# A change to a kernel

A Trainium2 kernel in raw Bass. Each change is traced through the code before it is run; then its result is given, and at the end why.

## The inputs

From the reference program:

~~~python
kernel_name = 'mk_seq_preln_d1_jaxref_r8_34f60e'
_drawn_inputs = setup_inputs
def setup_inputs(seed: int=0):
    np.random.seed(seed)
    _w = jnp.asarray
    def _L0_attn_setup():
        import jax, jax.numpy as jnp
        import numpy as np
        EPS = 1e-05
        NUM_HEADS = 16
        FEATURE_DIM = 16
        CHUNK = 64
        def _phi(x):
            f = x.shape[-1]
            return (x[..., :, None] * x[..., None, :]).reshape(*x.shape[:-1], f * f)
        key = jax.random.key(seed)
        ks = jax.random.split(key, 5)
        b, l, d = (4, 256, 128)
        h, f = (NUM_HEADS, FEATURE_DIM)
        hd = d // h
        scale = 0.02
        return {'hidden_states': jax.random.normal(ks[0], (b, l, d), jnp.float32), 'Wq': jax.random.normal(ks[1], (d, h * f), jnp.float32) * scale, 'Wk': jax.random.normal(ks[2], (d, h * f), jnp.float32) * scale, 'Wv': jax.random.normal(ks[3], (d, h * hd), jnp.float32) * scale, 'Wo': jax.random.normal(ks[4], (h * hd, d), jnp.float32) * scale}
    _L0_attn_in = _L0_attn_setup()
    def _L0_ffn_setup():
        import jax, jax.numpy as jnp
        import numpy as np
        B, S, D, E, K = (4, 256, 128, 8, 2)
        H = 4 * D
        key = jax.random.key(seed)
        ks = jax.random.split(key, 4)
        sc = lambda n: 1.0 / np.sqrt(n)
        return {'x': jax.random.normal(ks[0], (B, S, D), jnp.float32), 'gate_w': jax.random.normal(ks[1], (D, E), jnp.float32) * sc(D), 'gate_b': jnp.zeros((E,), jnp.float32), 'w1': jax.random.normal(ks[2], (E, D, H), jnp.float32) * sc(D), 'b1': jnp.zeros((E, H), jnp.float32), 'w2': jax.random.normal(ks[3], (E, H, D), jnp.float32) * sc(H), 'b2': jnp.zeros((E, D), jnp.float32)}
    _L0_ffn_in = _L0_ffn_setup()
    _d = {'L0_attn_hidden_states': _L0_attn_in['hidden_states'], 'L0_attn_Wq': _L0_attn_in['Wq'], 'L0_attn_Wk': _L0_attn_in['Wk'], 'L0_attn_Wv': _L0_attn_in['Wv'], 'L0_attn_Wo': _L0_attn_in['Wo'], 'L0_ffn_gate_w': _L0_ffn_in['gate_w'], 'L0_ffn_gate_b': _L0_ffn_in['gate_b'], 'L0_ffn_w1': _L0_ffn_in['w1'], 'L0_ffn_b1': _L0_ffn_in['b1'], 'L0_ffn_w2': _L0_ffn_in['w2'], 'L0_ffn_b2': _L0_ffn_in['b2']}
    _x0 = _d['L0_attn_hidden_states']
    _d['L0_attn_hidden_states'] = jax.random.normal(jax.random.fold_in(jax.random.key(seed), 1), (16, 256, 128), dtype=_x0.dtype)
    del _x0
    return _d
def setup_inputs(seed=0):
    import zlib
    import numpy as np
    out = dict(_drawn_inputs(seed))
    spreads = {'L0_ffn_gate_b': (0.0, 0.1), 'L0_ffn_b1': (0.0, 0.1), 'L0_ffn_b2': (0.0, 0.1)}
    factors = {}
    for name, (base, spread) in spreads.items():
        noise = np.random.default_rng([zlib.crc32(name.encode()), seed]).standard_normal(out[name].shape)
        drawn = base * np.exp(spread * noise) if base else spread * noise
        out[name] = jnp.asarray(drawn.astype(out[name].dtype))
    for name, factor in factors.items():
        out[name] = (out[name] * factor).astype(out[name].dtype)
    return out
~~~

## The kernel

This version passes the check below. Parts that the changes do not touch are left out, as marked.

~~~python
import math
import numpy as np
import concourse.bass as bass
from concourse import mybir
from contextlib import ExitStack
def after(engine, semaphore, count):
    if not (isinstance(count, int) and count <= 0):
        engine.wait_ge(semaphore, count)
def attention_moe_kernel(nc, x, Wq, Wk, Wv, Wo, gate_w, gate_b, w1, b1, w2, b2, out):
    fp32 = mybir.dt.float32
    bf16 = mybir.dt.bfloat16
    i32 = mybir.dt.int32
# ... lines 13 to 15 left out
    NB, L, D = x.shape
    P = 128
    NTK = L // P
    H, F, HD = 16, 16, 8
    E, _, FF = w1.shape
    FC = FF // P
# ... lines 22 to 25 left out
    Q_SCALE = float(F) ** -0.5
    HG = P // F
    NG = H // HG
    STRIP = 32
    SUB = 16
    GH = P // STRIP
    CH = P // 2
    NK = L // CH
    PLACE = [(c - 1) % NK for c in range(NK)]
# ... lines 35 to 38 left out
    PAIR = 2
    NP = NB // PAIR
    PT = PAIR * NTK
    DE = D + E
    VW = D // 2 + E
    ROWW = D + 3
    MEAN, FACTOR, IDCOL = D, D + 1, D + 2
# ... lines 46 to 50 left out
    EARLY = NP - 2
# ... lines 52 to 60 left out
    with ctx:
        def sb(name, shape, dt=fp32):
            return ctx.enter_context(nc.sbuf_tensor(name, shape, dt))
        def sem(name):
            return ctx.enter_context(nc.semaphore(name))
# ... lines 66 to 81 left out
        before = sb("before", [P, P], bf16)
        ones = sb("ones", [P, P], bf16)
        minus_half = sb("minus_half", [P, PAIR, NTK])
# ... lines 85 to 89 left out
        base = sb("base", [P, E])
# ... lines 91 to 95 left out
        powers = sb("powers", [1, PACK])
        rows = sb("rows", [P, NB, NTK, ROWW])
        stats1 = sb("stats1", [P, NB, NTK, 6])
        mv1 = sb("mv1", [P, NB, NTK, 2])
# ... lines 100 to 112 stand in the diff
        oT = sb("oT", [P, L])
        stats2 = sb("stats2", [P, NB, NTK, 6])
        ve2 = sb("ve2", [P, NB, NTK])
        rstd2 = sb("rstd2", [P, NB, NTK])
        raw_x = sb("raw_x", [P, NB, NTK, E])
        raw = sb("raw", [P, NB, NTK, E])
        scaled = sb("scaled", [P, PT, E])
        logit = sb("logit", [P, PT, E])
        top = sb("top", [P, PT])
        shifted = sb("shifted", [P, PT, E])
        expo = sb("expo", [P, PT, E])
        esum = sb("esum", [P, PT])
        rsum = sb("rsum", [P, PT])
        score = sb("score", [P, PT, E])
        gap = sb("gap", [P, PT, E, E])
        ahead = sb("ahead", [P, PT, E, E])
        rank = sb("rank", [P, PT, E])
        best = sb("best", [P, PT, E])
        key = sb("key", [P, PT, E])
        chosen = sb("chosen", [P, PT])
        onehot = sb("onehot", [P, PT + PT + 1, E], bf16)
        place = sb("place", [P, PT, E])
        picked = sb("picked", [P, 2, PT, E])
        taken = sb("taken", [P, 2, PT])
        slot_i = sb("slot_i", [P, NB, NTK], i32)
# ... lines 138 to 146 left out
        xr = [sb(f"xr{i}", [P, ROWW]) for i in range(XR)]
        xw = [sb(f"xw{i}", [P, D]) for i in range(2)]
        xwT = [sb(f"xwT{i}", [P, P]) for i in range(XWT)]
        hT = [sb(f"hT{i}", [P, FF]) for i in range(HT)]
# ... lines 151 to 161 stand in the diff
        gate_w_at = wv_sb[:, 0, D // 2:VW]
        up_bank = [[sc[:, 0, :], sc[:, 1, :]], [sc[:, 2, :], sc[:, 3, :]]]
        xw_bank = p6[:, :]
        down_bank = [av[:, :], p5[:, :]]
# ... lines 166 to 170 left out
        bias_in = sem("bias_in")
# ... lines 172 to 177 left out
        gate_made = sem("gate_made")
        x_in = [sem(f"x_in{b}") for b in range(NB)]
        ln1_step = sem("ln1_step")
        ln1_stats = sem("ln1_stats")
# ... lines 182 to 187 stand in the diff
        k_done = sem("k_done")
        half_q = sem("half_q")
        half_k = sem("half_k")
        half_q_ready = sem("half_q_ready")
        half_k_ready = [sem(f"half_k_ready{r}") for r in range(2)]
        q_ready = sem("q_ready")
        k_ready = [sem(f"k_ready{r}") for r in range(2)]
        v_done = sem("v_done")
        v_ready = sem("v_ready")
        raw_ready = sem("raw_ready")
# ... lines 198 to 205 left out
        x2_ready = sem("x2_ready")
# ... lines 207 to 216 left out
        counts_read = sem("counts_read")
# ... lines 218 to 238 left out
        CORE, LATE, TAIL, LOGITS, CHOICE, SEND = 1, 2, 3, 4, 5, 5
        PERIODS = range(-1, NB + CORE)
        def of(p, lag):
            return p - lag if 0 <= p - lag < NB else None
        def pair_of(p, lag):
            return (p - lag) // PAIR if 0 <= p - lag < NB and (p - lag) % PAIR == 0 else None
        def ln1_count(b):
            return b + 1 if b < PAIR else b // PAIR + PAIR
# ... lines 247 to 273 left out
        def _(sp):
            def load_x(b):
                sp.dma_start(rows[:, b, :, 0:D], x[b].rearrange("(j p) d -> p j d", p=P)).then_inc(x_in[b], 16)
# ... lines 277 to 281 left out
            sp.dma_start(wo_sb[:, 0:D], Wo).then_inc(wo_in, 16)
            sp.dma_start(wv_sb[:, :, 0:D // 2], Wv.rearrange("p (r w) -> p r w", r=2)).then_inc(wv_in, 16)
            for b in range(2, 6):
                load_x(b)
            sp.dma_start(gb_sb[:, :], gate_b.partition_broadcast(P)).then_inc(bias_in, 16)
# ... lines 287 to 311 left out
            sp.wait_ge(rows_out[0], 16 * EARLY * PT)
# ... lines 313 to 326 left out
            sp.wait_ge(rows_out[1], 16 * (NP - EARLY) * PT)
# ... lines 328 to 339 left out
        def _(act):
            def copy_gate():
                act.wait_ge(gate_step, 1)
                nc.scalar.copy(wv_sb[:, :, D // 2:VW], centred.unsqueeze(1).broadcast_to([P, 2, E])).then_inc(gate_made, 1)
            def square(b, u):
                act.wait_ge(scored, NU * b + u + 1)
                after(act, av_done, b - 1 if u < 2 else b)
                nc.scalar.activation(unit(b, u)[:, :, :], sc[:, :, 0:WIDTH[u]], ACT.Square,
                                     scale=Q_SCALE).then_inc(squared, 1)
            def exponent(k):
                act.wait_ge(shifted_ready, k + 1)
                after(act, onehot_ready, k)
                nc.scalar.activation(expo[:, :, :], shifted[:, :, :], ACT.Exp).then_inc(expo_ready, 1)
            def copy_xnT(b):
                act.wait_ge(tn_done, b + 1)
                after(act, v_done, b - 1)
                nc.scalar.copy(xnT[b % 2][:, :], p6[:, 0:L]).then_inc(xnT_ready, 1)
            def copy_q(b):
                act.wait_ge(q_done, b + 1)
                after(act, scored, NU * (b - 1))
                nc.scalar.copy(q_sb[b % 2][:, :], p6[:, :]).then_inc(q_ready, 1)
            def part_k(b):
                act.wait_ge(k_done, b + 1)
# ... lines 363 to 368 stand in the diff
                for r in range(2):
                    half = slice(CH * r, CH * (r + 1))
                    ins = nc.scalar.copy(v_ext[b % 2][half, :, :, SUB * r:SUB * r + HD],
                                         values[half, :, 0:D // 2].rearrange("p c (x d) -> p c x d", d=HD))
                ins.then_inc(v_ready, 1)
            def half_keys(h, done, ready):
                act.wait_ge(done, 1)
                nc.scalar.activation(k_sb[0][:, h:h + 1, :, 0, :], by_chunk(first_k[h]), ACT.Copy,
                                     scale=parity[:, 0:1]).then_inc(ready, 1)
            copy_gate()
            copy_xnT(0)
            act.wait_ge(dve_const, 2)
            half_keys(0, half_k, half_k_ready[0])
            def first_period():
                square(0, 0)
                copy_xnT(1)
                act.wait_ge(q_ready, 1)
                half_keys(1, k_done, k_ready[0])
                square(0, 1)
                act.wait_ge(dve_const, 5)
# ... lines 389 to 397 stand in the diff
                if core is None:
                    continue
                if core == 0:
# ... lines 401 to 417 stand in the diff
                act.wait_ge(xwt_done, t + 1)
                after(act, up_done, t - XWT + 1)
                nc.scalar.copy(xwT[t % XWT][:, :], xw_bank[:, 0:P]).then_inc(xwT_ready, 1)
            def normalise(t):
                act.wait_ge(xr_in[t % XR], 16 * (t // XR + 1))
                after(act, xwt_done, t - 1)
                nc.scalar.activation(xw[t % 2][:, :], xr[t % XR][:, 0:D], ACT.Identity, bias=xr[t % XR][:, MEAN:MEAN + 1],
                                     scale=xr[t % XR][:, FACTOR:FACTOR + 1]).then_inc(xw_ready, 1)
            def relu_low(t, e):
                act.wait_ge(up_done, t + 1)
                after(act, down_done, t - HT + 1)
                for c in range(FC // 2):
                    ins = nc.scalar.activation(hT[t % HT][:, c * P:(c + 1) * P], up_bank[t % 2][0][:, c * P:(c + 1) * P],
                                               ACT.Relu, bias=b1_sb[:, bass.ds(e * FC + c, 1)])
# ... lines 432 to 452 left out
        def _(pool):
# ... lines 454 to 460 left out
            nc.gpsimd.iota(parity_i[:, :], pattern=[[0, 1]], base=0, channel_multiplier=1).then_inc(pool_step, 1)
            pool.wait_ge(pool_step, 1)
            nc.gpsimd.affine_select(out=ident[:, :], in_=ident[:, :], compare_op=ALU.not_equal, fill=1.0,
                                    base=0, pattern=[[-1, P]], channel_multiplier=1).then_inc(pool_step, 1)
            nc.gpsimd.affine_select(out=before[:, :], in_=before[:, :], compare_op=ALU.is_gt, fill=0.0,
                                    base=0, pattern=[[1, P]], channel_multiplier=-1)
            nc.gpsimd.affine_select(out=triangle[:, :], in_=triangle[:, :], compare_op=ALU.is_ge, fill=0.0,
                                    base=0, pattern=[[1, P]], channel_multiplier=-1)
            nc.gpsimd.affine_select(out=ties[:, :, :], in_=ties[:, :, :], compare_op=ALU.is_gt, fill=TINY,
                                    base=0, pattern=[[1, E], [-1, E]], channel_multiplier=0)
            nc.gpsimd.iota(number1_i[:, :], pattern=[[1, E]], base=1, channel_multiplier=0)
            nc.gpsimd.iota(tile_i[:, :], pattern=[[1, WIDE]], base=0, channel_multiplier=0).then_inc(pool_step, 1)
# ... lines 473 to 475 left out
            def mask(b, u):
# ... lines 477 to 480 left out
                nc.gpsimd.tensor_tensor(own, own, not_after(own), ALU.mult).then_inc(masked, 1)
            def norm1_root(n, at):
                pool.wait_ge(ln1_stats, n)
                nc.gpsimd.tensor_scalar_add(ve1[:, at, :], mv1[:, at, :, 1], LN_EPS).then_inc(ln1_var, 1)
                pool.wait_ge(ln1_var, n)
                nc.gpsimd.tensor_tensor(rstd1[:, at, :], ve1[:, at, :], minus_half[:, 0:at.stop - at.start, :],
                                        ALU.pow).then_inc(ln1_rstd, 1)
            def norm2_root(k):
                pool.wait_ge(ln2_stats, PAIR * k + PAIR)
                nc.gpsimd.tensor_scalar_add(of_pair(ve2, k), of_pair(rows, k)[:, :, :, FACTOR],
                                            LN_EPS).then_inc(ln2_var, 1)
                pool.wait_ge(ln2_var, k + 1)
                nc.gpsimd.tensor_tensor(of_pair(rstd2, k), of_pair(ve2, k), minus_half[:, :, :],
                                        ALU.pow).then_inc(ln2_rstd, 1)
            def scatter(b):
                pool.wait_ge(slots_ready, b // PAIR + 1)
# ... lines 497 to 500 left out
                for j in range(NTK):
                    nc.gpsimd.indirect_dma_start(
                        out=region, out_offset=bass.IndirectOffsetOnAxis(ap=slot_i[:, b, j:j + 1], axis=0),
                        in_=rows[:, b, j, :], in_offset=None).then_inc(rows_out[b // (PAIR * EARLY)], 16)
            nc.gpsimd.memset(pad_rows[:, :, :], 0.0)
            nc.gpsimd.iota(rows[:, :, 0, IDCOL].bitcast(i32), pattern=[[L, NB]], base=CH, channel_multiplier=1)
            nc.gpsimd.iota(rows[0:CH, :, 1, IDCOL].bitcast(i32), pattern=[[L, NB]], base=L - CH,
                           channel_multiplier=1).then_inc(pool_step, 1)
            pool.wait_ge(pool_step, 4)
            nc.gpsimd.iota(rows[CH:P, :, 1, IDCOL].bitcast(i32), pattern=[[L, NB]], base=0,
# ... lines 511 to 513 left out
            for b in range(PAIR):
                norm1_root(b + 1, slice(b, b + 1))
# ... lines 516 to 520 left out
                    in_=y_sb[t % Y][:, :], in_offset=None,
                    bounds_check=TOK - 1, oob_is_err=False).then_inc(y_out[t % Y], 16)
            for p in PERIODS:
                core, send, roots1, logits = of(p, CORE), of(p, SEND), pair_of(p, -3), pair_of(p, LOGITS)
                if core is None:
# ... lines 526 to 536 stand in the diff
                if roots1 == 2:
                    norm1_root(ln1_count(2 * PAIR), slice(2 * PAIR, 3 * PAIR))
                if send is not None and p < NB:
                    scatter(send)
                mask(core, 2)
            norm2_root(NP - 1)
# ... lines 543 to 550 left out
        def _(dve):
            def norm1_stats(batches, n):
                for b in batches:
                    dve.wait_ge(x_in[b], 16)
                    for j in range(NTK):
                        ins = nc.vector.bn_stats(stats1[:, b, j, :], rows[:, b, j, 0:D])
                ins.then_inc(ln1_step, 1)
                dve.wait_ge(ln1_step, n)
                for b in batches:
                    for j in range(NTK):
                        ins = nc.vector.bn_aggr(mv1[:, b, j, :], stats1[:, b, j, :])
                ins.then_inc(ln1_stats, 1)
            def norm1_apply(b):
                dve.wait_ge(ln1_rstd, ln1_count(b))
                after(dve, tn_done, b - 1)
                for j in range(NTK):
                    ins = nc.vector.tensor_scalar(xn[b % 2][:, j, :], rows[:, b, j, 0:D], mv1[:, b, j, 0:1],
                                                  rstd1[:, b, j:j + 1], ALU.subtract, ALU.mult)
                ins.then_inc(xn_ready, 1)
                nc.vector.tensor_tensor(std1[:, b, :], ve1[:, b, :], rstd1[:, b, :], ALU.mult)
# ... lines 571 to 579 left out
            nc.vector.tensor_scalar_add(centre[:, :], ident[:, :], -1.0 / D).then_inc(dve_const, 1)
            norm1_stats((0,), 1)
            norm1_apply(0)
            norm1_stats((1,), 2)
            nc.vector.memset(v_ext[0][:, :, :, :], 0.0)
            dve.wait_ge(pool_step, 3)
            for r in range(2):
# ... lines 587 to 592 stand in the diff
                nc.vector.tensor_scalar(k_sb[b % 2][:, :, :, 1, :], by_chunk(p5[:, :]), parity[:, 1:2], None,
                                        ALU.mult).then_inc(k_ready[1], 1)
            def half_keys(h, taken, ready):
                dve.wait_ge(taken, 1)
                nc.vector.tensor_scalar(k_sb[0][:, h:h + 1, :, 1, :], by_chunk(first_k[h]), parity[:, 1:2], None,
                                        ALU.mult).then_inc(ready, 1)
            def half_queries(h, done, ready):
                dve.wait_ge(done, 1)
                nc.vector.tensor_copy(q_sb[0][:, h * L:(h + 1) * L], first_q[h]).then_inc(ready, 1)
            def gate_x(b):
                dve.wait_ge(v_ready, b + 1)
                for r in range(2):
                    half = slice(CH * r, CH * (r + 1))
                    ins = nc.vector.tensor_tensor(raw_x[half, b, :, :], values[half, r::2, D // 2:VW],
                                                  std1[half, b, :].unsqueeze(2).broadcast_to([CH, NTK, E]), ALU.mult)
# ... lines 608 to 618 stand in the diff
                dve.wait_ge(den_step, 3 * b + 2)
                nc.vector.tensor_tensor(o_sb[:, :, :, :, :].rearrange("p n g r d -> p (n g) r d"), heads[:, :, :, 0:HD],
                                        rden[:, :, :].unsqueeze(3).broadcast_to([P, NG * L // STRIP, 2, HD]),
                                        ALU.mult).then_inc(den_step, 1)
                dve.wait_ge(den_step, 3 * b + 3)
                after(dve, wo_done, b)
                nc.vector.transpose(oT[:, :], o_sb[:, :, :, :, :].rearrange("p n g r d -> p (n g r d)")).then_inc(oT_ready, 1)
            def residual(b):
                dve.wait_ge(wo_done, b + 1)
                nc.vector.tensor_tensor(rows[:, b, :, 0:D], output_bank(b)[:, :, 0:D], rows[:, b, :, 0:D], ALU.add)
                dve.wait_ge(raw_ready, b + 1)
                nc.vector.tensor_tensor(raw[:, b, :, :], output_bank(b)[:, :, D:DE], raw_x[:, b, :, :],
                                        ALU.add).then_inc(x2_ready, 1)
            def norm2_stats(b):
                dve.wait_ge(x2_ready, b + 1)
                for j in range(NTK):
                    ins = nc.vector.bn_stats(stats2[:, b, j, :], rows[:, b, j, 0:D])
                ins.then_inc(ln2_step, 1)
                dve.wait_ge(ln2_step, b + 1)
                for j in range(NTK):
                    ins = nc.vector.bn_aggr(rows[:, b, j, MEAN:FACTOR + 1], stats2[:, b, j, :])
# ... lines 640 to 647 left out
            def route_logits(k):
                def then(n, ins):
                    logits_then(k, n, ins)
                dve.wait_ge(ln2_rstd, k + 1)
                then(1, nc.vector.tensor_tensor(scaled[:, :, :], of_pair(raw, k).rearrange("p b j e -> p (b j) e"),
                                                wide(flat(of_pair(rstd2, k))), ALU.mult))
                then(2, nc.vector.tensor_tensor(logit[:, :, :], scaled[:, :, :], shared(gb_sb[:, :]), ALU.add))
                then(3, nc.vector.reduce_max(top[:, :], logit[:, :, :], AX.X))
                after(dve, expo_ready, k)
                nc.vector.tensor_tensor(shifted[:, :, :], logit[:, :, :], wide(top[:, :]),
                                        ALU.subtract).then_inc(shifted_ready, 1)
# ... lines 659 to 674 left out
            def route_sum(k):
                def then(n, ins):
                    choice_then(k, n, ins)
                dve.wait_ge(expo_ready, k + 1)
                then(1, nc.vector.reduce_sum(esum[:, :], expo[:, :, :], AX.X))
                then(2, nc.vector.reciprocal(rsum[:, :], esum[:, :]))
            def route_score(k):
                def then(n, ins):
                    choice_then(k, n, ins)
                then(3, nc.vector.tensor_tensor(score[:, :, :], expo[:, :, :], wide(rsum[:, :]), ALU.mult))
                then(4, nc.vector.scalar_tensor_tensor(out=key[:, :, :], in0=score[:, :, :], scalar=0.0,
                                                       in1=best[:, :, :], op0=ALU.is_gt, op1=ALU.mult))
                then(5, nc.vector.reduce_max(chosen[:, :], key[:, :, :], AX.X))
            def route_onehot(k):
                after(dve, prefix_done, k)
                nc.vector.tensor_tensor(onehot[:, PT:2 * PT, :], key[:, :, :], wide(chosen[:, :]),
                                        ALU.is_equal).then_inc(onehot_ready, 1)
                dve.wait_ge(onehot_ready, k + 1)
# ... lines 693 to 702 stand in the diff
                dve.wait_ge(place_step, 4 * k + n)
            def route_taken(k):
                def then(n, ins):
                    place_then(k, n, ins)
                then(2, nc.vector.tensor_tensor(picked[:, 1, :, :], onehot[:, PT:2 * PT, :], place[:, :, :], ALU.mult))
                then(3, nc.vector.reduce_sum(taken[:, :, :], picked[:, :, :, :], AX.X))
            def route_rows(k):
                def then(n, ins):
                    place_then(k, n, ins)
                then(4, nc.vector.tensor_tensor(of_pair(rows, k)[:, :, :, FACTOR],
                                                taken[:, 0, :].rearrange("p (b j) -> p b j", b=PAIR),
                                                of_pair(rstd2, k), ALU.mult))
                nc.vector.scalar_tensor_tensor(out=of_pair(rows, k)[:, :, :, SHIFT], in0=of_pair(rows, k)[:, :, :, MEAN],
                                               scalar=-1.0, in1=of_pair(rows, k)[:, :, :, FACTOR],
                                               op0=ALU.mult, op1=ALU.mult)
                nc.vector.scalar_tensor_tensor(out=flat(of_pair(slot_i, k)), in0=chosen[:, :], scalar=float(REGION),
                                               in1=taken[:, 1, :], op0=ALU.mult, op1=ALU.add).then_inc(slots_ready, 1)
# ... lines 720 to 724 left out
            def table_parts(bank):
                at, parts = 0, []
# ... lines 727 to 736 left out
            def first_counts(parts):
                ntile, step = parts[0:2]
                dve.wait_ge(counts_read, EARLY)
                dve.wait_ge(q_ready, NB)
# ... lines 741 to 744 left out
            def second_counts(parts):
                ntile, step = parts[0:2]
                dve.wait_ge(counts_read, NP)
# ... lines 748 to 789 left out
            for p in PERIODS:
                new, core, late, tail, nxt = of(p, 0), of(p, CORE), of(p, LATE), of(p, TAIL), of(p, -1)
                stats, logits, choice = pair_of(p, -4), pair_of(p, LOGITS), pair_of(p, CHOICE)
                if p == 0:
                    half_queries(0, half_q, half_q_ready)
                    half_keys(0, half_k_ready[0], half_k_ready[1])
                    norm1_apply(1)
# ... lines 797 to 800 left out
                    nc.vector.tensor_copy(wo_sb[:, D:DE], gated).then_inc(gate_made, 1)
                    half_queries(1, q_done, q_ready)
                    dve.wait_ge(dve_const, 4)
                    for i in range(2):
                        for r in range(2):
                            last = nc.vector.memset(v_ext[i][CH * r:CH * (r + 1), :, :, SUB * r + HD:SUB * r + HD + 1], 1.0)
                    last.then_inc(dve_const, 1)
                    half_keys(1, k_ready[0], k_ready[1])
                    dve.wait_ge(pool_step, 3)
                    nc.vector.tensor_scalar(upto[:, :, :], ties[0:1, :, :].rearrange("p a b -> p b a"), 0.0, None, ALU.is_gt)
# ... lines 811 to 821 stand in the diff
                    tiles_before(first)
# ... lines 823 to 851 stand in the diff
                if p == NB:
                    first_left(first)
                    route_logits(logits)
                    route_ahead(logits)
                    route_best(logits)
            def relu_high(t, e):
                dve.wait_ge(up_done, t + 1)
                after(dve, down_done, t - HT + 1)
                for c in range(FC // 2, FC):
                    at = (c - FC // 2) * P
                    ins = nc.vector.tensor_scalar(hT[t % HT][:, c * P:(c + 1) * P], up_bank[t % 2][1][:, at:at + P],
                                                  b1_sb[:, bass.ds(e * FC + c, 1)], 0.0, ALU.add, ALU.max)
                ins.then_inc(hT_high, 1)
            def begin_y(t, e):
                written(dve, t - Y)
                nc.vector.tensor_tensor(y_sb[t % Y][:, :], xr[t % XR][:, 0:D], b2_sb[:, bass.ds(e * D, D)],
                                        ALU.add).then_inc(y_begun, 1)
            def end_y(t):
                dve.wait_ge(down_done, t + 1)
                dve.wait_ge(y_begun, t + 1)
                nc.vector.tensor_tensor(y_sb[t % Y][:, :], down_bank[t % 2][:, 0:D], y_sb[t % Y][:, :],
# ... lines 873 to 925 left out
        def _(pe):
            def mm(o, l, r, start=True, stop=True):
                return nc.tensor.matmul(o, lhsT=l, rhs=r, start=start, stop=stop)
            def transpose(o, i):
                return nc.tensor.transpose(o, i, ident[:, :])
            def pieces(u):
                at = 0
                for g, c in UNITS[u]:
                    lo, hi = MEETS[c]
                    yield g, c, lo, hi, slice(at, at + hi - lo)
                    at += hi - lo
            def score(b, u):
                if b == 0 and u == 0:
                    pe.wait_ge(half_q_ready, 1)
                    pe.wait_ge(half_k_ready[0], 1)
                    pe.wait_ge(half_k_ready[1], 1)
                if u == (1 if b == 0 else 0):
                    pe.wait_ge(q_ready, b + 1)
                    pe.wait_ge(k_ready[0], b + 1)
                    pe.wait_ge(k_ready[1], b + 1)
                after(pe, squared, NU * b + u)
                for g, c, lo, hi, at in pieces(u):
                    for n in range(GH):
                        strip = slice(STRIP * n, STRIP * (n + 1))
                        last = mm(sc[:, n, at], k_sb[b % 2][strip, g, PLACE[c], :, :].rearrange("p r t -> p (r t)"),
                                  q_sb[b % 2][strip, g * L + lo:g * L + hi])
                last.then_inc(scored, 1)
# ... lines 953 to 958 stand in the diff
                                 v_ext[b % 2][:, PLACE[c], GH * g + n, :], unit(b, u)[:, n, at], start=c == 0, stop=c == 1)
                    return ins
                both = list(pieces(1))
                pe.wait_ge(masked, NU * b + 1)
# ... lines 963 to 970 left out
            def transpose_xn(b):
                pe.wait_ge(xn_ready, b + 1)
                if b == 1:
                    pe.wait_ge(half_q_ready, 1)
                else:
                    after(pe, q_ready, b)
                for j in range(NTK):
                    last = transpose(p6[:, j * P:(j + 1) * P], xn[b % 2][:, j, :])
# ... lines 979 to 998 stand in the diff
                for c in range(NK):
                    for r in range(2):
                        last = mm(values[CH * r:CH * (r + 1), c, :], xnT[b % 2][:, c * CH:(c + 1) * CH], wv_sb[:, r, :])
                last.then_inc(v_done, 1)
# ... lines 1003 to 1013 stand in the diff
                    last = mm(output_bank(b)[:, j, :], oT[:, j * P:(j + 1) * P], wo_sb[:, :])
# ... lines 1015 to 1027 stand in the diff
                mm(centred, centre[:, :], gw_sb[:, :]).then_inc(gate_step, 1)
            def turn_output():
                pe.wait_ge(wo_in, 16)
                pe.wait_ge(gate_made, 1)
                transpose(turned, wo_sb[:, 0:D]).then_inc(gate_step, 1)
            def gate_output():
                pe.wait_ge(gate_made, 2)
                mm(gated, woT[:, :], gate_w_at).then_inc(gate_step, 1)
            def stay_busy(n, bank):
                for _ in range(n):
                    mm(bank, ones[:, :], ones[:, :].unsqueeze(1).broadcast_to([P, 4, P]))
            pe.wait_ge(pool_step, 1)
            stay_busy(6, sc[:, 0, :])
            pe.wait_ge(dve_const, 2)
            centre_gate()
            stay_busy(2, sc[:, 0, :])
            transpose_xn(0)
            pe.wait_ge(wk_in, 16)
            pe.wait_ge(xnT_ready, 1)
# ... lines 1047 to 1049 left out
            def first_period():
                score(0, 0)
                turn_output()
                project_half(first_k[1], wk_sb, 1, k_done)
                gate_output()
                project_half(first_q[1], wq_sb, 1, q_done)
                transpose_xn(1)
                score(0, 1)
# ... lines 1058 to 1068 stand in the diff
                if core == 0:
# ... lines 1070 to 1092 stand in the diff
                transpose(xw_bank[:, 0:P], xw[t % 2][:, :]).then_inc(xwt_done, 1)
            def go_up(t):
                pe.wait_ge(w1_in[t % W1], 16 * (t // W1 + 1))
                pe.wait_ge(xwT_ready, t + 1)
                if t == 0:
                    pe.wait_ge(squared, NU * NB)
                after(pe, hT_low, t - 1)
                after(pe, hT_high, t - 1)
                for c in range(FC):
                    at = (c % (FC // 2)) * P
                    last = mm(up_bank[t % 2][c // (FC // 2)][:, at:at + P], w1_t[t % W1][:, c * P:(c + 1) * P],
                              xwT[t % XWT][:, :])
                last.then_inc(up_done, 1)
            def go_down(t, e):
                pe.wait_ge(hT_low, t + 1)
                pe.wait_ge(hT_high, t + 1)
                after(pe, y_ready, t - 1)
                if t == 0:
                    pe.wait_ge(u_ready, NB)
                if t == 1:
                    pe.wait_ge(k_ready[1], NB)
                for c in range(FC):
                    last = mm(down_bank[t % 2][:, 0:D], hT[t % HT][:, c * P:(c + 1) * P],
                              w2_sb[:, bass.ds(e * (FC * D) + c * D, D)], start=c == 0, stop=c == FC - 1)
                last.then_inc(down_done, 1)
# ... lines 1118 to 1120 left out
            pe.wait_ge(x2_ready, NB - 2)
            stay_busy(3, p5[:, :])
            project_o(NB - 2)
# ... lines 1124 to 1126 left out
            transpose_xw(0)
            transpose_xw(1)
            for t in range(TILES):
                go_up(t)
                if t == WAVE:
                    e = e + experts(pe, 1)
                if t == 0:
                    stay_busy(6, p5[:, :])
                    project_o(NB - 1)
                if t + 2 < TILES:
                    transpose_xw(t + 2)
                if t >= LAG:
                    go_down(t - LAG, e[t - LAG])
                if t == 1:
                    prefix(NP - 2)
                if t == 6:
                    prefix(NP - 1)
# ... lines 1144 to 1147 left out
def kernel(**inputs):
# ... lines 1149 to 1155 left out
    D, H, HD, GH = 128, 16, 8, 4
# ... lines 1157 to 1168 left out
~~~

## The check

Each version is built for the chip and then run in the instruction-level simulator with its race detector on. The run must end, and the outputs must be finite and agree with the reference within bounds. A version can fail by a data race, a semaphore race, a deadlock, NaN or inf, wrong values, a read of memory that it has not written, or a refusal by the build. The simulator fills memory that was never written with NaN and refuses most reads of bytes that still belong to an earlier tile.

## Change 1, to the kernel above

~~~diff
--- before.py
+++ after.py
@@ -100,13 +100,13 @@
         ve1 = sb("ve1", [P, NB, NTK])
         rstd1 = sb("rstd1", [P, NB, NTK])
         std1 = sb("std1", [P, NB, NTK])
+        shift1 = sb("shift1", [P, NB, NTK])
         xn = [sb(f"xn{i}", [P, NTK, D]) for i in range(2)]
         xnT = [sb(f"xnT{i}", [P, L]) for i in range(2)]
         q_sb = [sb(f"q_sb{i}", [P, NG * L]) for i in range(2)]
         k_sb = [sb(f"k_sb{i}", [P, NG, NK, 2, CH]) for i in range(2)]
         v_ext = [sb(f"v_ext{i}", [P, NK, H // 2, STRIP]) for i in range(2)]
         scores = [[sb(f"scores{u}{i}", [P, GH, WIDTH[u]]) for i in range(2 if u < 2 else 1)] for u in range(NU)]
-        u_sb = sb("u_sb", [P, L // STRIP, NG, 2, SUB])
         den = sb("den", [P, NG * L // STRIP, 2])
         rden = sb("rden", [P, NG * L // STRIP, 2])
         o_sb = sb("o_sb", [P, L // STRIP, NG, 2, HD])
@@ -151,11 +151,14 @@
         y_sb = [sb(f"y_sb{i}", [P, D]) for i in range(Y)]
         sc = ctx.enter_context(nc.psum_tensor("sc", [P, GH, 512], fp32))
         av, p5, p6, p7 = [ctx.enter_context(nc.psum_tensor(n, [P, 512], fp32)) for n in ("av", "p5", "p6", "p7")]
-        values = p7[:, 0:NK * VW].rearrange("p (c d) -> p c d", c=NK)
-        counted = p7[:, NK * VW:NK * VW + (PT + 1) * E]
-        projected = [bank[:, 0:NTK * DE].rearrange("p (j d) -> p j d", j=NTK) for bank in (p5, p7)]
+        values = p5[:, 0:NK * VW].rearrange("p (c d) -> p c d", c=NK)
+        projected = [bank[:, 0:NTK * DE].rearrange("p (j d) -> p j d", j=NTK) for bank in (av, p5)]
+        u_ps = p7[:, :].rearrange("p (n g r w) -> p n g r w", n=L // STRIP, g=NG, r=2)
         def output_bank(b):
-            return projected[0 if b < NB - 2 else 1]
+            return projected[0 if b < NB - TAIL else 1]
+        def counted(k):
+            bank, at = (p6, 0) if k < EARLY else (p7, NTK * DE)
+            return bank[:, at:at + (PT + 1) * E]
         first_k = [p5[:, 0:L], av[:, 0:L]]
         first_q = [p6[:, 0:L], av[:, L:2 * L]]
         turned, centred, gated = p7[:, 0:D], p7[:, D:DE], p7[:, DE:DE + E]
@@ -182,6 +185,7 @@
         ln1_var = sem("ln1_var")
         ln1_rstd = sem("ln1_rstd")
         xn_ready = sem("xn_ready")
+        x_scaled = sem("x_scaled")
         tn_done = sem("tn_done")
         xnT_ready = sem("xnT_ready")
         q_done = sem("q_done")
@@ -363,6 +367,13 @@
                 after(act, scored, NU * (b - 1))
                 nc.scalar.activation(k_sb[b % 2][:, :, :, 0, :], by_chunk(p5[:, :]), ACT.Copy,
                                      scale=parity[:, 0:1]).then_inc(k_ready[0], 1)
+            def normalise_x(b):
+                act.wait_ge(x_scaled, b // PAIR - 1)
+                act.wait_ge(tn_done, b - 1)
+                for j in range(NTK):
+                    ins = nc.scalar.activation(xn[b % 2][:, j, :], rows[:, b, j, 0:D], ACT.Identity,
+                                               bias=shift1[:, b, j:j + 1], scale=rstd1[:, b, j:j + 1])
+                ins.then_inc(xn_ready, 1)
             def place_v(b):
                 act.wait_ge(v_done, b + 1)
                 after(act, av_done, b - 1)
@@ -389,9 +400,10 @@
                 place_v(0)
                 copy_q(1)
                 square(0, 2)
+                copy_xnT(2)
                 part_k(1)
-                copy_xnT(2)
                 place_v(1)
+                copy_q(2)
             for p in PERIODS:
                 new, core, nxt = of(p, 0), of(p, CORE), of(p, -1)
                 logits = pair_of(p, LOGITS)
@@ -401,17 +413,20 @@
                     first_period()
                     continue
                 square(core, 0)
+                if nxt is not None:
+                    copy_xnT(nxt)
                 if new is not None:
-                    copy_q(new)
                     part_k(new)
                 square(core, 1)
+                if p + 2 < NB:
+                    normalise_x(p + 2)
                 if logits is not None and p < NB:
                     exponent(logits)
                 square(core, 2)
-                if nxt is not None:
-                    copy_xnT(nxt)
                 if new is not None:
                     place_v(new)
+                if nxt is not None:
+                    copy_q(nxt)
                 if p == NB:
                     exponent(NP - 2)
             def copy_xwT(t):
@@ -526,11 +541,13 @@
                     continue
                 if p == NB:
                     scatter(send)
-                if logits is not None:
+                if logits is not None and p < NB:
                     norm2_root(logits)
                 if roots1 is not None and roots1 > 2:
                     norm1_root(ln1_count(PAIR * roots1), slice(PAIR * roots1, PAIR * roots1 + PAIR))
                 mask(core, 0)
+                if p == NB:
+                    norm2_root(logits)
                 if p == 1:
                     norm1_root(ln1_count(PAIR), slice(PAIR, 2 * PAIR))
                 mask(core, 1)
@@ -587,6 +604,12 @@
                 half = slice(CH * r, CH * (r + 1))
                 nc.vector.tensor_copy(causal[half, :], triangle[half, half])
             nc.vector.memset(onehot[:, :, :], 0.0).then_inc(dve_const, 1)
+            def norm1_scales(b):
+                dve.wait_ge(ln1_rstd, ln1_count(b))
+                at = slice(b, b + PAIR)
+                nc.vector.scalar_tensor_tensor(out=shift1[:, at, :], in0=mv1[:, at, :, 0], scalar=-1.0, in1=rstd1[:, at, :],
+                                               op0=ALU.mult, op1=ALU.mult).then_inc(x_scaled, 1)
+                nc.vector.tensor_tensor(std1[:, at, :], ve1[:, at, :], rstd1[:, at, :], ALU.mult)
             def part_k(b):
                 dve.wait_ge(k_ready[0], b + 1)
                 after(dve, scored, NU * (b - 1))
@@ -608,11 +631,11 @@
                 ins.then_inc(raw_ready, 1)
             def spread(b):
                 dve.wait_ge(av_done, b + 1)
-                nc.vector.transpose(u_sb[:, :, :, :, :].rearrange("p n g r w -> p g n (r w)"),
+                nc.vector.transpose(u_ps.rearrange("p n g r w -> p g n (r w)"),
                                     av[:, :].rearrange("p (g n w) -> p g n w", g=NG, w=STRIP)).then_inc(u_ready, 1)
             def divide(b):
                 dve.wait_ge(u_ready, b + 1)
-                heads = u_sb[:, :, :, :, :].rearrange("p n g r w -> p (n g) r w")
+                heads = u_ps.rearrange("p n g r w -> p (n g) r w")
                 nc.vector.tensor_scalar_add(den[:, :, :], heads[:, :, :, HD], ATT_EPS).then_inc(den_step, 1)
                 dve.wait_ge(den_step, 3 * b + 1)
                 nc.vector.reciprocal(rden[:, :, :], den[:, :, :]).then_inc(den_step, 1)
@@ -693,10 +716,10 @@
                 nc.vector.tensor_tensor(picked[:, 0, :, :], onehot[:, PT:2 * PT, :], score[:, :, :], ALU.mult)
             def route_place(k):
                 dve.wait_ge(prefix_done, k + 1)
-                nc.vector.tensor_tensor(place[:, :, :], counted[:, 0:PT * E].rearrange("p (j e) -> p j e", j=PT),
+                nc.vector.tensor_tensor(place[:, :, :], counted(k)[:, 0:PT * E].rearrange("p (j e) -> p j e", j=PT),
                                         shared(base[:, :]), ALU.add).then_inc(place_step, 1)
                 dve.wait_ge(place_step, 4 * k + 1)
-                nc.vector.tensor_tensor(base[:, :], base[:, :], counted[:, PT * E:(PT + 1) * E],
+                nc.vector.tensor_tensor(base[:, :], base[:, :], counted(k)[:, PT * E:(PT + 1) * E],
                                         ALU.add).then_inc(counts_read, 1)
             def place_then(k, n, ins):
                 ins.then_inc(place_step, 1)
@@ -811,11 +834,25 @@
                     nc.vector.tensor_scalar(tile_row[:, :], tile_i[:, :], float(P), None, ALU.mult)
                     norm1_stats((2, 3), ln1_count(2))
                     gate_x(0)
+                if p == 1:
+                    norm1_apply(2)
+                    part_k(1)
+                    norm1_apply(3)
+                    norm1_stats((4, 5), ln1_count(4))
+                    continue
+                if core is None or core < 1:
+                    continue
+                gate_x(core)
+                if choice is not None:
+                    route_sum(choice)
+                    route_score(choice)
+                    route_onehot(choice)
+                if pair_of(p, -2) is not None:
+                    norm1_scales(p + 2)
+                if stats is not None:
+                    norm1_stats((PAIR * stats, PAIR * stats + 1), ln1_count(PAIR * stats))
                 if tail is not None:
                     residual(tail)
-                if core is not None and core > 0:
-                    gate_x(core)
-                if tail is not None:
                     norm2_stats(tail)
                 if p == NB:
                     first_counts(first)
@@ -823,29 +860,18 @@
                     tiles_passed(first)
                     tiles_packed(first)
                     table_done(first, 0, tile_row)
-                if choice is not None:
-                    route_sum(choice)
-                    route_score(choice)
-                    route_onehot(choice)
-                if nxt is not None and nxt > 1:
-                    norm1_apply(nxt)
-                if logits == 0:
-                    dve.wait_ge(bias_in, 16)
-                if logits is not None and p < NB:
-                    route_logits(logits)
-                if new is not None and new > 0:
+                if new is not None:
                     part_k(new)
                 if choice is not None:
                     route_place(choice)
                     route_taken(choice)
                     route_rows(choice)
                 if logits is not None and p < NB:
+                    if logits == 0:
+                        dve.wait_ge(bias_in, 16)
+                    route_logits(logits)
                     route_ahead(logits)
                     route_best(logits)
-                if stats is not None and p > 0:
-                    norm1_stats((PAIR * stats, PAIR * stats + 1), ln1_count(PAIR * stats))
-                if p == 1:
-                    norm1_stats((4, 5), ln1_count(4))
                 if late is not None:
                     spread(late)
                     divide(late)
@@ -953,6 +979,7 @@
             def weigh(b):
                 pe.wait_ge(v_ready, b + 1)
                 after(pe, u_ready, b)
+                after(pe, x2_ready, min(b, NB - TAIL))
                 def weigh_piece(u, g, c, lo, hi, at):
                     for n in range(GH):
                         ins = mm(av[STRIP * n:STRIP * (n + 1), g * L + lo:g * L + hi],
@@ -979,20 +1006,23 @@
                 last.then_inc(tn_done, 1)
             def project_q(b):
                 pe.wait_ge(xnT_ready, b + 1)
+                after(pe, counts_read, (b - 1 - CHOICE) // PAIR + 1)
                 for g in range(NG):
                     last = mm(p6[:, g * L:(g + 1) * L], wq_sb[:, g * P:(g + 1) * P], xnT[b % 2][:, :])
                 last.then_inc(q_done, 1)
             def project_k(b):
                 after(pe, k_ready[1], b)
-                after(pe, x2_ready, b - 2)
+                after(pe, raw_ready, b)
                 for g in range(NG):
                     last = mm(p5[:, g * L:(g + 1) * L], wk_sb[:, g * P:(g + 1) * P], xnT[b % 2][:, :])
                 last.then_inc(k_done, 1)
             def project_half(out, weight, h, done):
                 mm(out, weight[:, h * P:(h + 1) * P], xnT[0][:, :]).then_inc(done, 1)
             def project_v(b):
-                after(pe, raw_ready, b)
-                after(pe, counts_read, (b - CHOICE) // PAIR + 1)
+                if b == 0:
+                    pe.wait_ge(half_k_ready[1], 1)
+                else:
+                    pe.wait_ge(k_ready[1], b + 1)
                 if b == 0:
                     pe.wait_ge(gate_made, 3)
                     pe.wait_ge(wv_in, 16)
@@ -1003,11 +1033,8 @@
             def project_o(b):
                 pe.wait_ge(oT_ready, b + 1)
                 after(pe, x2_ready, b)
-                if b < NB - 2:
-                    pe.wait_ge(k_ready[1], b + LATE + 1)
-                else:
+                if b >= NB - TAIL:
                     pe.wait_ge(raw_ready, NB)
-                    pe.wait_ge(counts_read, EARLY)
                 if b == 0:
                     pe.wait_ge(gate_made, 3)
                 for j in range(NTK):
@@ -1015,13 +1042,14 @@
                 last.then_inc(wo_done, 1)
             def prefix(k):
                 pe.wait_ge(onehot_ready, k + 1)
-                if k < NP - 2:
-                    pe.wait_ge(raw_ready, PAIR * k + CHOICE)
+                if k < EARLY:
+                    pe.wait_ge(xnT_ready, min(PAIR * k + CHOICE + 2, NB))
+                    pe.wait_ge(q_ready, min(PAIR * k + CHOICE + 1, NB))
                 else:
                     pe.wait_ge(x2_ready, NB)
-                mm(counted, before[:, :], onehot[:, PT:2 * PT + 1, :], stop=False)
+                mm(counted(k), before[:, :], onehot[:, PT:2 * PT + 1, :], stop=False)
                 for n in range(1, PT + 1):
-                    last = mm(counted, ones[:, :], onehot[:, PT - n:2 * PT + 1 - n, :], start=False, stop=n == PT)
+                    last = mm(counted(k), ones[:, :], onehot[:, PT - n:2 * PT + 1 - n, :], start=False, stop=n == PT)
                 last.then_inc(prefix_done, 1)
             def centre_gate():
                 pe.wait_ge(gate_in, 16)
@@ -1058,11 +1086,12 @@
                 project_q(1)
                 project_v(0)
                 score(0, 2)
+                transpose_xn(2)
                 project_k(1)
                 project_v(1)
-                transpose_xn(2)
+                project_q(2)
             for p in PERIODS:
-                new, core, late, nxt = of(p, 0), of(p, CORE), of(p, LATE), of(p, -1)
+                new, core, late, tail, nxt = of(p, 0), of(p, CORE), of(p, LATE), of(p, TAIL), of(p, -1)
                 choice = pair_of(p, CHOICE)
                 if core is None:
                     continue
@@ -1070,23 +1099,24 @@
                     first_period()
                     continue
                 score(core, 0)
+                if tail is not None:
+                    project_o(tail)
+                if nxt is not None:
+                    transpose_xn(nxt)
                 if new is not None:
-                    project_q(new)
                     project_k(new)
-                else:
+                if p == NB:
                     weigh(late)
                 score(core, 1)
                 if choice is not None:
                     prefix(choice)
-                if new is not None:
+                if p < NB:
                     weigh(late)
                 score(core, 2)
                 if new is not None:
                     project_v(new)
                 if nxt is not None:
-                    transpose_xn(nxt)
-                if new is not None:
-                    project_o(late)
+                    project_q(nxt)
             def transpose_xw(t):
                 pe.wait_ge(xw_ready, t + 1)
                 after(pe, xwT_ready, t)
~~~

### Trace

1. Inventory, in diff order.
 - `shift1` is added and `u_sb` dropped.
 - `values` moves to p5, `projected` to (av, p5), `u_ps` fills p7, and `counted(k)` is p6 for k<6, else p7 from column 272. `output_bank` switches at b=13.
 - Semaphore `x_scaled` is new. ACT gains `normalise_x`.
 - ACT order changes for `copy_xnT`, `copy_q` and `part_k`.
 - Pool delays `norm2_root` at p=16.
 - DVE gains `norm1_scales`; `spread` and `divide` use p7; `route_place` reads `counted(k)`; the period body is reordered.
 - PE waits change in `weigh`, `project_q/k/v/o` and `prefix`. PE order changes too.

2. Constants: NB=16, NTK=2, NK=4, PT=4, NP=8, EARLY=6, TAIL=3, DE=136, VW=72. `values` takes 288 columns, `projected` 272, `u_ps` 8·2·2·16=512, late `counted` 272..311. Each fits one 512-column bank. SBUF shrinks overall: `u_sb` was 2 KiB per partition and `shift1` is 128 bytes.

3. Operand legality. `spread` transposes fp32 from av into p7 on VectorE. `divide` multiplies PSUM `heads` by SBUF `rden`, so one tensor input is in PSUM; the PSUM page allows one such input and 4-byte writes. Nothing narrow is written.

4. Who writes xn? DVE applies 0 to 3 (2 and 3 at p=1), and ACT writes b=4..15 at p=b-2. At b=4, `act.wait_ge(x_scaled, 1)` is met by `norm1_scales(4)` at p=2, after both applies on DVE, so the two engines' `xn_ready` increments are ordered. At b=6 (p=4) the wait is 2, given by the second scales call. At b=15 it is 6, from scales(14) at p=12. `tn_done` b-1 protects the xn slot. shift1 = -mean·rstd, so rstd·x+shift1 equals the old value. Values hold.

5. Do the statistics arrive? `norm1_stats((4,5), 4)` runs at p=1, pool root 4 follows mask(0,2), and scales(4) at p=2 waits `ln1_rstd` 4. Next, stats (6,7) at p=2 gives 5, root at p=3, scales(6) at p=4. The chain is one direction.

6. First period. `project_v(0)` overwrites p5[0:288]; `half_k_ready[1]` ≥1 means ACT and DVE have read `first_k[0]`. `project_k(1)` waits `raw_ready` 1, from `gate_x(0)` at DVE p=0, which waits `v_ready` 1. `project_v(1)` waits `k_ready[1]` 2 from DVE `part_k(1)`, whose ACT half follows `copy_xnT(2)`. `copy_xnT(2)` waits `v_done` 1 and `tn_done` 3, both available. No cycle.

7. p6 at p=5, k=0. `transpose_xn(6)` waits `q_ready` 6. `prefix(0)` waits `xnT_ready` 7 (copies 0..6) and `q_ready` 6. `project_q(6)` waits `counts_read` (6-1-5)//2+1=1. So the counts are read before p6 is reused. At p=15, k=5: the minima give 16 and 16, and no `project_q` follows. The first expert rows need `rows_out[0]`, hence slots of pair 5, hence its count read. That closes.

8. Could a steady period deadlock? Take p=6. Pool's `norm2_root(1)` waits `ln2_stats` 4, from residual(3), which needs `project_o(3)`; that stands right after score(5,0) and needs `oT_ready` 4 from p=5. `weigh(4)` waits `x2_ready` 4, the same residual. ACT's exponent waits `route_logits(1)`, after DVE `part_k(6)`, whose ACT half comes earlier. `square(5,2)` waits `av_done` 5, and `weigh(4)` precedes score(5,2). All resolve. At p=16 `norm2_root(6)` waits 14, given by `norm2_stats(13)`.

9. av: `project_o(b)` waits `oT_ready` b+1, behind the spread that read av; `weigh(b)` waits `x2_ready` min(b,13), so residual(12) is the last av output read. p7: `spread` and `divide` stay on DVE with `den_step` waits, and the late prefixes wait `x2_ready` 16. Both banks close.

10. p5 at the tail. `project_o(13)` waits `raw_ready` 16, so K and values are read. Next, `pe.wait_ge(x2_ready, NB - 2)` is 14, meaning residual(13) has read p5, then `stay_busy(3, p5[:, :])`, then `project_o(14)` writes p5[0:272], since `output_bank(14)` is now p5 (it was p7).

11. Question: who protects output 14 until DVE's residual(14) reads it? PE goes on with `transpose_xw(0)`, `transpose_xw(1)`, `go_up(0)`, then at t==0 `stay_busy(6, p5[:, :])`, a matmul over all 512 columns of p5 with `start=True`. Only after that comes `project_o(15)`, whose `after(pe, x2_ready, b)` asks for 15. That wait stands behind the six dummy matmuls, so it does not guard them.

12. Can an indirect wait give `x2_ready` 15 first? `transpose_xw` waits `xw_ready`, fed by rows loaded for the early pairs 0..5. `go_up(0)` waits w1, `xwT_ready` and `squared` 48. Square(15,2) needs `av_done` 15, which is batch 14's weighing, not its residual. The early table is done at p=16 before `spread(14)`. `weigh(15)`, by its printed body, asks `x2_ready` only 13. None depends on residual(14). The lines between `project_o(NB - 2)` and `transpose_xw(0)`, and the ACT tail, are left out; nothing printed supplies the order. In the older layout output 14 sat in p7, so p5 was free from `x2_ready` 14 on.

13. If PE gets there first, dummy sums replace the attention output, or PE writes while VectorE reads one bank and quadrant, which the Trainium skill's PSUM page calls a `PSUM_COLLISION`. Even with lucky timing the write and the read remain unordered.

14. p5 again: `go_down(1)` waits `k_ready[1]` 16, while output 15 is now in p5 too. `prefix(6)` at t==1 waits `x2_ready` 16, and `go_down(1)` comes at t=1+LAG, so with LAG≥1 that is closed; LAG is not printed.

15. Weighing: the steady loop, ACT's new xn path and the p6 sharing hold. The fault expected first is `stay_busy(6, p5)` against residual(14)'s read of p5, unordered on the printed lines. The remaining doubt is a wait among the omitted tail lines. The forecast is a data race.

Verdict before the run: it fails with a data race (chance of passing: 27 in 100).

### Result

The version failed with a data race.

~~~text
PsumBankConflict: PSUM bank conflict (core 0): PE WRITE(p5) and the earlier DVE READ(p5) both use PSUM bank 5, partitions 0-31, and nothing orders them: the earlier instruction is DVE instruction #488 and engine PE is only synchronized with DVE instructions through #482.
Prior Instruction I-3597 : DVE TensorTensor wait:S[raw_ready]>=15 out=[dt.float32@raw_set+224:[[256, 128], [1, 16]]] in=[dt.float32@p5_set+128:[[512, 128], [136, 2], [1, 8]], dt.float32@raw_x_set+224:[[256, 128], [1, 16]]] op=AluOpType.add  update:S[x2_ready]++1
Current Instruction I-6695 :  PE Matmult out=[dt.float32@p5_set:[[512, 128], [1, 512]]] in=[dt.bfloat16@ones_set:[[128, 128], [0, 4], [1, 128]], dt.bfloat16@ones_set:[[128, 128], [1, 128]]] start_tensor_calc=True stop_tensor_calc=True tile_size=(128, 128) tile_position=(0, 0) 
~~~

## Trying a fix

Step 11 found it: #488 is residual(14), `raw_x` offset 224 = 14·16. PE stands at #482 through `x2_ready` 14 when `stay_busy(6, p5[:, :])` writes. Moving it to sc bank 2 needs no wait. `go_down(1)` also keeps p5's old reader as its guard.

~~~diff
--- before.py
+++ after.py
@@ -1141,5 +1141,5 @@
                     pe.wait_ge(u_ready, NB)
                 if t == 1:
-                    pe.wait_ge(k_ready[1], NB)
+                    pe.wait_ge(x2_ready, NB)
                 for c in range(FC):
                     last = mm(down_bank[t % 2][:, 0:D], hT[t % HT][:, c * P:(c + 1) * P],
@@ -1162,5 +1162,5 @@
                     e = e + experts(pe, 1)
                 if t == 0:
-                    stay_busy(6, p5[:, :])
+                    stay_busy(6, sc[:, 2, :])
                     project_o(NB - 1)
                 if t + 2 < TILES:
~~~

`go_up(0)` has waited `squared` 48, so sc bank 2 has no pending reader, and up-projections next use it in `go_up(1)`, behind on PE. `project_o(15)` still waits `x2_ready` 15 before writing p5. `go_down(1)` now waits for residual(15), whose projection is issued at t == 0, so no cycle forms. The remaining risk is a second fault in the late prefixes or in those left-out tail lines that the stopped run never reached. Chance of passing: 84 in 100.

The patched version passed the check.

The pass confirms that the two hunks together leave no conflict that the check finds; it was not run on a chip. Sending the dummies to bank 2 of `sc` cures the fault and keeps them ahead of the wait for `x2_ready` 15. With LAG≥1, which is not printed, `prefix(6)` has already waited for 16 when `go_down(1)` comes. One sentence of the try is false: PE does not stand at #482 through `x2_ready` 14. `residual(13)` gives that count, and after it DVE still issues `norm2_stats(13)`, the early table, `spread(14)` and `divide(14)` before `residual(14)`, which is more than the five instructions between #482 and #488. `project_o(14)` has also waited for `oT_ready` 15, so PE was already past that count. It was still not past #488.

## Why change 1 failed

The deciding rule, from the message and the Trainium skill's PSUM page, is that two engines on one bank and quadrant must be ordered. Before the change output 14 stood in p7; `residual(13)` was the last output read of p5, and `pe.wait_ge(x2_ready, NB - 2)` covered it. A chip could be harmed: the page reports `PSUM_COLLISION` and wrong reads, and dummies landing early would replace output 14 (not run).

The trace in hindsight. The forecast was right, by the right cause; steps 10 to 12 decided it. Step 5 is false where it says "pool root 4 follows mask(0,2)": `if roots1 == 2` stands after `mask(core, 1)` and before `mask(core, 2)`, so the root follows mask(0,1); the chain still closes. Step 12 left the tail lines open, and the message settles that they do not supply the order. Step 14 rested on LAG≥1, which is not printed; in the patched version `go_down(1)` waits for `x2_ready` 16 itself, so that point no longer needs it.

To carry over. When a result moves to another PSUM bank, list every later writer of that bank, warm-up matmuls with unused results included, and check that each one on another engine than the reader is ordered, by a wait of its own or through earlier waits, after the moved result's last read.
